# Filler matmuls on TensorE in the setup, first and last attention passes and row-phase start, to keep its clock warm

A Trainium2 kernel in raw Bass, reviewed for correctness before it was run.

## The reference

~~~python
import numpy as np
import jax
import jax.numpy as jnp
def _softmax(x, axis=-1):
    return jax.nn.softmax(x, axis=axis)
def _gelu(x):
    return jax.nn.gelu(x, approximate=True)
def _silu(x):
    return jax.nn.silu(x)
def _sigmoid(x):
    return jax.nn.sigmoid(x)
def _layernorm(x, axis=-1, eps=1e-05):
    m = jnp.mean(x, axis=axis, keepdims=True)
    v = jnp.var(x, axis=axis, keepdims=True)
    return (x - m) / jnp.sqrt(v + eps)
def _scatter_add(tgt, idx, src, axis=0):
    return tgt.at[idx].add(src)
def _segment_sum(src, seg, n):
    return jax.ops.segment_sum(src, seg, n)
kernel_name = 'mk_flamingo_gated_d2_seqx_r4_1fc200'
def setup_inputs(seed: int=0):
    np.random.seed(seed)
    _w = jnp.asarray
    def _rec_inputs():
        import jax
        import jax.numpy as jnp
        _rk = jax.random.key(seed)
        x = -0.0002928 + 1 * jax.random.normal(jax.random.fold_in(_rk, 1), (32, 256, 256), jnp.float32)
        _lenS = 256 - jax.random.randint(jax.random.fold_in(_rk, 7), (32,), 0, max(1, 256 // 4) + 1, jnp.int32)
        _lenS2 = 120 - jax.random.randint(jax.random.fold_in(_rk, 8), (32,), 0, max(1, 120 // 4) + 1, jnp.int32)
        _ctx_2048P = jax.random.normal(jax.random.fold_in(_rk, 11), (32, 16, 512), jnp.float32)
        _ctx_2048c = jax.random.dirichlet(jax.random.fold_in(_rk, 511), 0.3 * jnp.ones((16,), jnp.float32), (32, 120))
        _ctx_2048t = jnp.einsum('bsk,bkd->bsd', _ctx_2048c, _ctx_2048P)
        _ctx_2048t = _ctx_2048t * jax.lax.rsqrt(jnp.mean(jnp.square(_ctx_2048t)) + 1e-12) * 0.953939
        ctx_2048 = -0.000514642 + 1.00011 * (_ctx_2048t + 0.3 * jax.random.normal(jax.random.fold_in(_rk, 611), (32, 120, 512), jnp.float32))
        _validS = jnp.arange(256)[None, :] < _lenS[:, None]
        _validS2 = jnp.arange(120)[None, :] < _lenS2[:, None]
        _causal = jnp.tril(jnp.ones((256, 256), dtype=bool))
        mask_BxS2_if0 = jnp.where(jnp.ones((32, 120), dtype=bool), 4, 0).astype(jnp.int32)
        _g = jax.random.normal(jax.random.fold_in(_rk, 9001), (2, 2), jnp.float32)
        _g = jnp.sign(_g) * jnp.maximum(jnp.abs(_g), 1.0) + (_g == 0) * 1.0
        g_xattn = _g[0]
        g_ffn = _g[1]
        return (x, ctx_2048, mask_BxS2_if0, g_xattn, g_ffn)
    x, ctx_2048, mask_BxS2_if0, g_xattn, g_ffn = _rec_inputs()
    def _L0_xattn_setup():
        import jax, jax.numpy as jnp
        import numpy as np
        NUM_HEADS = 16
        key = jax.random.key(seed)
        ks = jax.random.split(key, 5)
        dim = 256
        B, N, N_c = (4, 256, 64)
        x = jax.random.normal(ks[0], (B, N, dim), dtype=jnp.float32)
        context = jax.random.normal(ks[1], (B, N_c, 2 * dim), dtype=jnp.float32)
        w_qkv = jax.random.normal(ks[2], (3 * dim, dim), dtype=jnp.float32) * 0.02
        w_proj = jax.random.normal(ks[3], (dim, dim), dtype=jnp.float32) * 0.02
        b_proj = jax.random.normal(ks[4], (dim,), dtype=jnp.float32) * 0.02
        return {'x': x, 'context': context, 'w_qkv': w_qkv, 'w_proj': w_proj, 'b_proj': b_proj}
    _L0_xattn_all = _L0_xattn_setup()
    _L0_xattn_in = {k: v for k, v in _L0_xattn_all.items() if k in ('w_qkv', 'w_proj', 'b_proj')}
    del _L0_xattn_all
    def _L0_ffn_setup():
        import jax, jax.numpy as jnp
        import numpy as np
        IN_FEATURES = 256
        OUT_FEATURES = 256
        B, S = (8, 1024)
        key = jax.random.key(seed)
        kx, kw = jax.random.split(key)
        x = jax.random.normal(kx, (B, S, IN_FEATURES), dtype=jnp.float32)
        weight = jax.random.normal(kw, (OUT_FEATURES, IN_FEATURES), dtype=jnp.float32) * 0.1
        bias = jnp.zeros((OUT_FEATURES,), dtype=jnp.float32)
        return {'x': x, 'weight': weight, 'bias': bias}
    _L0_ffn_all = _L0_ffn_setup()
    _L0_ffn_in = {k: v for k, v in _L0_ffn_all.items() if k in ('weight', 'bias')}
    del _L0_ffn_all
    def _L1_xattn_setup():
        import jax, jax.numpy as jnp
        import numpy as np
        B, L, P = (4, 1024, 256)
        D_MODEL = 256
        D_GLOBAL = 512
        HEADDIM = 32
        EPSILON = 0.001
        RMS_EPS = 1e-05
        def rmsnorm(x, g, eps=RMS_EPS):
            var = jnp.mean(jnp.square(x), axis=-1, keepdims=True)
            return x * jax.lax.rsqrt(var + eps) * g
        def _hnet_depool(h, h_patch_full, patch_lens):
            h_patch = h_patch_full[..., :D_MODEL]
            bsz, plen = (h_patch.shape[0], h_patch.shape[1])
            seqlen = h.shape[1]
            logp = jnp.full((bsz, plen), -EPSILON, dtype=jnp.float32)
            bidx = jnp.cumsum(patch_lens, axis=1) - 1
            boundary_mask = jnp.zeros((bsz, seqlen), dtype=jnp.int32)
            boundary_mask = boundary_mask.at[jnp.arange(bsz)[:, None], bidx].set(1)
            dt = (-jnp.log(-jnp.expm1(logp))).astype(h_patch.dtype)
            x = h_patch / dt[..., None]
            n_heads = D_MODEL // HEADDIM
            A = -jnp.ones((n_heads,), dtype=jnp.float32)
            bcoef = jnp.exp(logp).astype(h_patch.dtype)
            x4 = x.reshape(bsz, plen, n_heads, HEADDIM)
            a = jnp.exp(dt[:, :, None] * A[None, None, :])
            u = (dt * bcoef)[:, :, None, None] * x4
            a_b = jnp.broadcast_to(a[..., None], u.shape)
            def comb(lft, rgt):
                aL, uL = lft
                aR, uR = rgt
                return (aL * aR, uL * aR + uR)
            _, s = jax.lax.associative_scan(comb, (a_b, u), axis=1)
            depool = s.reshape(bsz, plen, D_MODEL)
            plug = jnp.clip(jnp.cumsum(boundary_mask, axis=1) - 1, 0, plen - 1)
            depool_out = depool[jnp.arange(bsz)[:, None], plug]
            return depool_out + h
        key = jax.random.key(seed)
        k1, k2, k3, k4 = jax.random.split(key, 4)
        embeds = jax.random.normal(k1, (B, L, D_MODEL), dtype=jnp.float32)
        patch_embeds = jax.random.normal(k2, (B, P, D_GLOBAL), dtype=jnp.float32)
        patch_lens = jnp.full((B, P), L // P, dtype=jnp.int64)
        W_in = jax.random.normal(k3, (D_MODEL, D_MODEL), dtype=jnp.float32) * 0.02
        b_in = jnp.zeros((D_MODEL,), dtype=jnp.float32)
        g_res = jnp.ones((D_MODEL,), dtype=jnp.float32)
        g_init = jnp.ones((D_GLOBAL,), dtype=jnp.float32)
        return {'embeds': embeds, 'patch_embeds': patch_embeds, 'patch_lens': patch_lens, 'W_in': W_in, 'b_in': b_in, 'g_res': g_res, 'g_init': g_init}
    _L1_xattn_all = _L1_xattn_setup()
    _L1_xattn_in = {k: v for k, v in _L1_xattn_all.items() if k in ('W_in', 'b_in', 'g_res', 'g_init')}
    del _L1_xattn_all
    def _L1_ffn_setup():
        import jax, jax.numpy as jnp
        import numpy as np
        INT8_MAX = 127.0
        def _absmax_scale(x, axes):
            amax = jnp.max(jnp.abs(x), axis=axes, keepdims=True)
            return jnp.maximum(amax, 1e-12) / INT8_MAX
        key = jax.random.key(seed)
        k1, k2 = jax.random.split(key)
        lhs = jax.random.normal(k1, (4, 2048, 256), dtype=jnp.float32)
        rhs = jax.random.normal(k2, (256, 256), dtype=jnp.float32)
        return {'lhs': lhs, 'rhs': rhs}
    _L1_ffn_all = _L1_ffn_setup()
    _L1_ffn_in = {k: v for k, v in _L1_ffn_all.items() if k in ('rhs',)}
    del _L1_ffn_all
    return {'x': x, 'ctx_2048': ctx_2048, 'mask_BxS2_if0': mask_BxS2_if0, 'g_xattn': g_xattn, 'g_ffn': g_ffn, 'L0_xattn_w_qkv': _L0_xattn_in['w_qkv'], 'L0_xattn_w_proj': _L0_xattn_in['w_proj'], 'L0_xattn_b_proj': _L0_xattn_in['b_proj'], 'L0_ffn_weight': _L0_ffn_in['weight'], 'L0_ffn_bias': _L0_ffn_in['bias'], 'L1_xattn_W_in': _L1_xattn_in['W_in'], 'L1_xattn_b_in': _L1_xattn_in['b_in'], 'L1_xattn_g_res': _L1_xattn_in['g_res'], 'L1_xattn_g_init': _L1_xattn_in['g_init'], 'L1_ffn_rhs': _L1_ffn_in['rhs']}
def reference(x, ctx_2048, mask_BxS2_if0, g_xattn, g_ffn, L0_xattn_w_qkv, L0_xattn_w_proj, L0_xattn_b_proj, L0_ffn_weight, L0_ffn_bias, L1_xattn_W_in, L1_xattn_b_in, L1_xattn_g_res, L1_xattn_g_init, L1_ffn_rhs):
    import jax
    import jax.numpy as jnp
    def _L0_xattn_ref(x, context, w_qkv, w_proj, b_proj):
        import jax, jax.numpy as jnp
        import numpy as np
        NUM_HEADS = 16
        B, N, C = x.shape
        H = NUM_HEADS
        D = C // H
        scale = D ** (-0.5)
        qkv = (x @ w_qkv.T).reshape(B, N, 3, H, D).transpose(2, 0, 3, 1, 4)
        q, k, v = (qkv[0], qkv[1], qkv[2])
        N_c = context.shape[1]
        kv = context.reshape(B, N_c, 2, H, D).transpose(2, 0, 3, 1, 4)
        extra_k, extra_v = (kv[0], kv[1])
        k = jnp.concatenate([extra_k, k], axis=2)
        v = jnp.concatenate([extra_v, v], axis=2)
        dtype = q.dtype
        attn = jnp.einsum('bhnd,bhmd->bhnm', q * scale, k).astype(jnp.float32)
        attn = jax.nn.softmax(attn, axis=-1).astype(dtype)
        out = jnp.einsum('bhnm,bhmd->bhnd', attn, v)
        out = out.transpose(0, 2, 1, 3).reshape(B, N, C)
        return out @ w_proj.T + b_proj
    def _L0_ffn_ref(x, weight, bias):
        import jax, jax.numpy as jnp
        import numpy as np
        IN_FEATURES = 256
        OUT_FEATURES = 256
        B, S = (8, 1024)
        w_scale = jnp.mean(jnp.abs(weight))
        q_weight = jnp.sign(weight) * (jnp.abs(weight) > 0.5 * w_scale).astype(weight.dtype)
        i_scale = jnp.max(jnp.abs(x)) / 127.0
        q_input = jnp.clip(jnp.round(x / i_scale), -128.0, 127.0)
        out = jnp.einsum('bsk,ok->bso', q_input, q_weight) * w_scale * i_scale
        out = out + bias
        return out
    def _L1_xattn_ref(embeds, patch_embeds, patch_lens, W_in, b_in, g_res, g_init):
        import jax, jax.numpy as jnp
        import numpy as np
        B, L, P = (4, 1024, 256)
        D_MODEL = 256
        D_GLOBAL = 512
        HEADDIM = 32
        EPSILON = 0.001
        RMS_EPS = 1e-05
        def rmsnorm(x, g, eps=RMS_EPS):
            var = jnp.mean(jnp.square(x), axis=-1, keepdims=True)
            return x * jax.lax.rsqrt(var + eps) * g
        def _hnet_depool(h, h_patch_full, patch_lens):
            h_patch = h_patch_full[..., :D_MODEL]
            bsz, plen = (h_patch.shape[0], h_patch.shape[1])
            seqlen = h.shape[1]
            logp = jnp.full((bsz, plen), -EPSILON, dtype=jnp.float32)
            bidx = jnp.cumsum(patch_lens, axis=1) - 1
            boundary_mask = jnp.zeros((bsz, seqlen), dtype=jnp.int32)
            boundary_mask = boundary_mask.at[jnp.arange(bsz)[:, None], bidx].set(1)
            dt = (-jnp.log(-jnp.expm1(logp))).astype(h_patch.dtype)
            x = h_patch / dt[..., None]
            n_heads = D_MODEL // HEADDIM
            A = -jnp.ones((n_heads,), dtype=jnp.float32)
            bcoef = jnp.exp(logp).astype(h_patch.dtype)
            x4 = x.reshape(bsz, plen, n_heads, HEADDIM)
            a = jnp.exp(dt[:, :, None] * A[None, None, :])
            u = (dt * bcoef)[:, :, None, None] * x4
            a_b = jnp.broadcast_to(a[..., None], u.shape)
            def comb(lft, rgt):
                aL, uL = lft
                aR, uR = rgt
                return (aL * aR, uL * aR + uR)
            _, s = jax.lax.associative_scan(comb, (a_b, u), axis=1)
            depool = s.reshape(bsz, plen, D_MODEL)
            plug = jnp.clip(jnp.cumsum(boundary_mask, axis=1) - 1, 0, plen - 1)
            depool_out = depool[jnp.arange(bsz)[:, None], plug]
            return depool_out + h
        h = rmsnorm(embeds, g_res)
        h = jnp.einsum('bld,ed->ble', h, W_in) + b_in
        h_patch = rmsnorm(patch_embeds, g_init)
        return _hnet_depool(h, h_patch, patch_lens)
    def _L1_ffn_ref(lhs, rhs):
        import jax, jax.numpy as jnp
        import numpy as np
        INT8_MAX = 127.0
        def _absmax_scale(x, axes):
            amax = jnp.max(jnp.abs(x), axis=axes, keepdims=True)
            return jnp.maximum(amax, 1e-12) / INT8_MAX
        lhs_scale = _absmax_scale(lhs, (2,))
        rhs_scale = _absmax_scale(rhs, (0,))
        q_lhs = jnp.clip(jnp.round(lhs / lhs_scale), -INT8_MAX, INT8_MAX).astype(jnp.int8)
        q_rhs = jnp.clip(jnp.round(rhs / rhs_scale), -INT8_MAX, INT8_MAX).astype(jnp.int8)
        acc = jax.lax.dot_general(q_lhs, q_rhs, (((2,), (0,)), ((), ())), preferred_element_type=jnp.int32)
        return acc.astype(jnp.float32) * lhs_scale * rhs_scale
    x = x + jnp.tanh(g_xattn[0]) * _L0_xattn_ref(_layernorm(x, axis=-1), ctx_2048, L0_xattn_w_qkv, L0_xattn_w_proj, L0_xattn_b_proj)
    x = x + jnp.tanh(g_ffn[0]) * _L0_ffn_ref(_layernorm(x, axis=-1), L0_ffn_weight, L0_ffn_bias)
    x = x + jnp.tanh(g_xattn[1]) * _L1_xattn_ref(_layernorm(x, axis=-1), ctx_2048, mask_BxS2_if0, L1_xattn_W_in, L1_xattn_b_in, L1_xattn_g_res, L1_xattn_g_init)
    x = x + jnp.tanh(g_ffn[1]) * _L1_ffn_ref(_layernorm(x, axis=-1), L1_ffn_rhs)
    return x
_drawn_inputs = setup_inputs
def setup_inputs(seed=0):
    import zlib
    import numpy as np
    out = dict(_drawn_inputs(seed))
    spreads = {'g_ffn': (-1.0, 0.2),
     'L0_ffn_bias': (0.0, 0.1),
     'L1_xattn_b_in': (0.0, 0.1),
     'L1_xattn_g_res': (1.0, 0.2),
     'L1_xattn_g_init': (1.0, 0.2)}
    factors = {'L0_xattn_w_qkv': 5.187, 'L0_xattn_b_proj': 4.045}
    for name, (base, spread) in spreads.items():
        noise = np.random.default_rng([zlib.crc32(name.encode()), seed]).standard_normal(out[name].shape)
        drawn = base * np.exp(spread * noise) if base else spread * noise
        out[name] = jnp.asarray(drawn.astype(out[name].dtype))
    for name, factor in factors.items():
        out[name] = (out[name] * factor).astype(out[name].dtype)
    return out
~~~

## The kernel before

This version passed the check below.

Parts that the change does not touch are left out, as marked.

~~~python
import math
from contextlib import ExitStack
import concourse.bass as bass
from concourse import mybir
F32 = mybir.dt.float32
BF16 = mybir.dt.bfloat16
I32 = mybir.dt.int32
ALU = mybir.AluOpType
ACT = mybir.ActivationFunctionType
AX = mybir.AxisListType
def flamingo_two_layers(
    nc: bass.Bass,
    x: bass.AP,
    ctx_2048: bass.AP,
    patch_lens: bass.AP,
    g_xattn: bass.AP,
    g_ffn: bass.AP,
    w_qkv: bass.AP,
    w_proj: bass.AP,
    b_proj: bass.AP,
    w_ternary: bass.AP,
    b_ternary: bass.AP,
# ... lines 23 to 28 left out
):
    NB, S, C = x.shape
    NP, CC = ctx_2048.shape[1:]
    P = 128
    T = S // P
    KT = C // P
    H = 16
    D = C // H
    HU = H // 2
    KEYS = S + NP
    KEYP = 3 * P
    NKT = KEYP // P
    FC = S + KEYS
    SLOTS = 6
    KR = SLOTS * D
    KM = KR + 3
    VW = 32
    HG = 4
    NG = H // HG
    HS = NG * NKT * 2
    SR = 3
    PR = 12
    assert HS % SR == 0 and HS % PR == 0 and H * T % HS == 8
    SCALE = D ** -0.5
    LN_EPS = 1e-5
    RMS_EPS = 1e-5
    ROUND = 1.5 * 2.0 ** 23
    FAR = 16.0
    DT = -math.log(-math.expm1(-0.001))
    BCOEF = math.exp(-0.001)
    assert (S, C, T, KT) == (256, 256, 2, 2) and NP <= P and CC == 2 * C
    Q_PART = [0, 0, 1, 1, 0, 2]
    K_PART = [0, 1, 0, 1, 2, 0]
    powers_dram = nc.dram_tensor("powers", (NB, NP, S), F32, kind="Internal").ap()
    plug_dram = nc.dram_tensor("plugs", (NB, S), F32, kind="Internal").ap()
    input_dram = nc.dram_tensor("recurrence_input", (NB, NP, C), F32, kind="Internal").ap()
    x_rows = x.rearrange("b (t p) c -> b p t c", p=P)
    out_rows = out.rearrange("b (t p) c -> b p t c", p=P)
    with ExitStack() as ctx:
        def sb(name, shape, dt=F32):
            return ctx.enter_context(nc.sbuf_tensor(name, shape, dt))
        def ps(name, shape, dt=F32):
            return ctx.enter_context(nc.psum_tensor(name, shape, dt))
        def sem(name):
            return ctx.enter_context(nc.semaphore(name))
# ... lines 74 to 76 left out
        ones = sb("ones", [P, P])
        onesb = sb("onesb", [P, P], BF16)
        ones2 = sb("ones2", [P, S])
        mhalf = sb("mhalf", [P, NB * T])
# ... lines 81 to 132 left out
        u_in = sb("u_in", [P, 2, C])
        st_ps = [ps(f"st_ps{i}", [P, 512]) for i in range(SR)]
        ms_ps = [ps(f"ms_ps{i}", [P, 512]) for i in range(2)]
        pv_ps = ps("pv_ps", [P, 512])
        misc = ps("misc", [P, 512])
# ... lines 138 to 155 left out
        KON = 4 * HU * KEYP // 2
        ONES_PAIR = 1.0 + 0x3F80 * 2.0 ** -23
# ... lines 158 to 167 left out
        q3T = bparts[:, 5 * T * C:6 * T * C].rearrange("p (k r) -> p k r", k=KT)
        m1_ps = st_ps[0:2]
        m2_ps = [st_ps[2], aux]
        outb = xn
        mvt = sb("mvt", [P, T, 2])
# ... lines 173 to 259 left out
        def wait(e, semaphore, value):
            if not isinstance(value, int) or value > 0:
                e.wait_ge(semaphore, value)
        def own_wait(e, semaphore, value):
            e.wait_ge(semaphore, value)
            e.sem_inc(s_waits)
        def splits(B, m):
            return 0 if isinstance(B, int) and B * 2 + m == 0 else (B * 2 + m - 1) * 4
        def live(b):
            return not isinstance(b, int) or 0 <= b < NB
        JOBS = {
            "xT": (0, 1, 1, 2), "q": (0, 2, 4, 2), "k": (0, 8, 4, 2), "proj": (0, 14, 4, -1), "v": (0, 20, 4, 1),
# ... lines 272 to 274 left out
        AT = {
# ... lines 276 to 279 left out
        FIRST, LAST = -3, NB
        HOTS = 4
        HOT0 = HS - 1 - NB // HOTS
        LOOP0, LOOP1 = 2, NB - 6
        def job_no(b, name):
            bank, at = JOBS[name][:2]
            mine = [(u, off) for m, u, _, off in JOBS.values() if m == bank]
            if isinstance(b, int):
                n = sum(live(i + off) for i in range(FIRST, b) for _, off in mine)
                return n + sum(live(b + off) for u, off in mine if u < at)
            return (b - LOOP0) * len(mine) + job_no(LOOP0, name)
        def wait_full(e, b, name):
            e.wait_ge(s_full[JOBS[name][0]], job_no(b, name) + 1)
        def wait_taken(e, b, name):
            e.wait_ge(s_free[JOBS[name][0]], job_no(b, name) + 1)
        def own_wait_full(e, b, name):
            own_wait(e, s_full[JOBS[name][0]], job_no(b, name) + 1)
        def own_wait_taken(e, b, name):
            own_wait(e, s_free[JOBS[name][0]], job_no(b, name) + 1)
        def maxima_of(u):
            counts = [1, 1, 2, 1, 2, 1] * NG
            for j in range(sum(counts[:u]), sum(counts[:u + 1])):
                yield (0, 12 + j // T, j % T) if j < 4 * T else (1, j // T - 4, j % T)
        def iterations(e, body, setup={}):
            for b in range(FIRST, LOOP0):
                body(b // 2, b % 2)
                if b in setup:
                    setup[b]()
            with e.Fori(LOOP0 // 2, LOOP1 // 2) as i:
                body(i, 0)
                body(i, 1)
            for b in range(LOOP1, LAST + 1):
                body(b // 2, b % 2)
        N_IDENT = 4
        N_IOTA = 17
        N_SEL = 20
        N_V = 22
        N_CONST = 24
        N_W = 5
        N_ROW = 3
        ROW_DONE = 17
        STACK = 2 * SLOTS * 16
        block = ctx.enter_context(nc.Block())
        def sync_attention(sp):
            sp.dma_start(st_qkv, w_qkv.rearrange("(o p) c -> p o c", p=P)).then_inc(d_qkv, 16)
            for dst, src in ((gates[:, 0:2], g_xattn.partition_broadcast(P)), (gates[:, 2:4], g_ffn.partition_broadcast(P))):
                sp.dma_start(dst, src).then_inc(d_gate, 16)
            sp.dma_start(cx[0:NP, 0, :], ctx_2048[0]).then_inc(d_cx[0], 16)
            sp.dma_start(xs[:, 1, :, :], x_rows[1]).then_inc(d_x[1], 16)
            for dst, src in (
                (bias_p[:, :], b_proj.partition_broadcast(P)),
                (bias_0[:, :], b_ternary.partition_broadcast(P)),
                (ginit[:, :], g_init[0:C].partition_broadcast(P)),
            ):
                sp.dma_start(dst, src).then_inc(d_bias, 16)
            sp.dma_start(st_proj, w_proj.rearrange("(o p) c -> p o c", p=P)).then_inc(d_proj, 16)
            for dst, src in (
                (lens_i[:, :], patch_lens),
                (u_in[NP:NP + 1, 0, :], b_in.rearrange("(o c) -> o c", o=1)),
                (u_in[NP:NP + 1, 1, :], b_in.rearrange("(o c) -> o c", o=1)),
            ):
                sp.dma_start(dst, src).then_inc(d_w, 16)
            for k in range(KT):
                sp.dma_start(gres_c[:, k:k + 1], g_res[k * P:(k + 1) * P].rearrange("(p o) -> p o", o=1)).then_inc(d_w, 16)
            sp.dma_start(cx[0:NP, 1, :], ctx_2048[1]).then_inc(d_cx[1], 16)
            def stack(B, par, m):
                r = 2 * par + m
                U = B * 2 + m
                wait(sp, s_st, (U - 3) * (HS // 2))
                for part, steps in ((0, 1), (1, 3), (2, 4)):
                    if isinstance(B, int) and B == 0 and m == 1:
                        sp.wait_ge(s_split0, steps)
                    else:
                        sp.wait_ge(s_split, splits(B, m) + steps)
                    for slot in range(SLOTS):
# ... lines 355 to 359 left out
            def body(i, par):
                b, opp = i * 2 + par, 1 - par
                if isinstance(b, int) and b == NB - 1:
                    sp.wait_ge(s_st, (NB - 1) * HS)
                    for dst, src in ((st_in, w_in), (st_w1, w_int8), (st_w0, w_ternary)):
# ... lines 365 to 371 left out
                if live(b + 1):
                    own_wait(sp, s_u, (b + 1) * 4 + 4)
                    sp.dma_start(input_dram[b + 1], u_in[0:NP, opp, :]).then_inc(d_dep[opp], 16)
                if isinstance(b, int) and b == 0:
                    sp.wait_ge(s_plugs, 3)
                    sp.dma_start(plug_dram, plugs).then_inc(d_plugs, 16)
# ... lines 378 to 397 left out
        def pool_attention(pool):
# ... lines 399 to 405 left out
            pool.memset(ones2[:, :], 1.0).then_inc(s_const, 1)
            pool.memset(onesb[:, :], 1.0).then_inc(s_const, 1)
            for c, value in enumerate((128.0 - ROUND, -ROUND, -128.0)):
                pool.memset(cst[:, c:c + 1], value).then_inc(s_const, 1)
# ... lines 410 to 432 left out
            def split_neg(B, m, b):
# ... lines 434 to 436 left out
                if live(B - 1):
                    own_wait_full(pool, b - 1, "neg1" if m else "neg0")
                pool.tensor_scalar(negp[:, m, :, 0, :], f, 1.0, 0.0, ALU.mult, ALU.add).then_inc(s_negc, 1)
                own_wait(pool, s_negc, c + 1)
# ... lines 441 to 460 left out
            def body(i, par):
# ... lines 462 to 464 left out
                if live(b + 1):
                    B = b + 1
# ... lines 467 to 477 left out
                if live(b + 3):
                    B = b + 3
                    own_wait(pool, s_stat0, (B + 1) * 4)
                    pool.tensor_scalar(rn0[:, 0, :], mv0[:, :, 1], 1.0, LN_EPS, ALU.mult, ALU.add).then_inc(s_rn0, 1)
                    pool.wait_ge(s_rn0, B * 3 + 1)
                    if live(B - 1):
                        pool.wait_ge(s_xn, B * 2)
                    pool.tensor_tensor(rn0[:, 1, :], rn0[:, 0, :], mhalf[:, 0:T], ALU.pow).then_inc(s_rn0, 1)
                    pool.wait_ge(s_rn0, B * 3 + 2)
                    pool.tensor_tensor(rn0[:, 2, :], rn0[:, 1, :], mv0[:, :, 0], ALU.mult).then_inc(s_rn0, 1)
                if live(b + 2):
                    split(b, 0, i, par, opp)
                if live(b + 3):
                    B = b + 3
                    pool.wait_ge(s_xn, B * 2 + 2)
                    if isinstance(b, int) and B == 0:
                        pool.wait_ge(s_bias, 3)
                    for t in range(T):
                        pool.tensor_tensor(xs[:, B, t, :], xs[:, B, t, :], bias_p[:, :], ALU.add).then_inc(s_xb, 1)
                if live(b + 1):
                    split_neg(b + 1, 0, b)
                if live(b):
                    own_wait(pool, d_plug[par], i * 16 + 16)
                    pool.tensor_scalar(plug[0:NP, par, :], plug[0:NP, par, :], 0.0, iota_n[0:NP, :], ALU.add, ALU.add).then_inc(s_dist, 1)
                if live(b + 2) and live(b + 1):
                    split(b, 1, i, par, opp)
                if live(b - 1):
                    own_wait(pool, s_x1, (b - 1) * 6 + 4)
                    pool.tensor_copy(mv1[:, bass.ds((b - 1) * T, T), :], mvt[:, :, :]).then_inc(s_std, 1)
                    pool.tensor_scalar(rs[:, :], mvt[:, :, 1], 1.0, LN_EPS, ALU.mult, ALU.add).then_inc(s_std, 1)
                    own_wait(pool, s_std, (b - 1) * 3 + 2)
                    pool.tensor_tensor(rs1[:, bass.ds((b - 1) * T, T)], rs[:, :], mhalf[:, 0:T], ALU.pow).then_inc(s_std, 1)
            iterations(pool, body, {-3: values_pad, -2: keys_pad})
        def tensor_attention(pe):
            pe.wait_ge(s_const, N_IDENT)
            pe.wait_ge(d_qkv, 16)
            for k in range(KT):
                for o in range(3 * C // P):
                    bank, at = (st_ps[k], o) if o < 4 else (st_ps[2], k * 2 + o - 4)
                    mm = pe.transpose(bank[:, at * P:(at + 1) * P], st_qkv[:, o, k * P:(k + 1) * P], ident[:, :])
            mm.then_inc(s_set_pe, 1)
            def setup():
                pe.wait_ge(d_proj, 16)
                for k in range(KT):
                    for o in range(C // P):
                        mm = pe.transpose(pv_ps[:, k * C + o * P:k * C + (o + 1) * P], st_proj[:, o, k * P:(k + 1) * P], ident[:, :])
                mm.then_inc(s_set_pe, 1)
                pe.wait_ge(s_ends, 4)
                pe.transpose(st_ps[0][0:NP, 0:NB], ends[:, :], ident[0:NB, 0:NB]).then_inc(s_set_pe, 1)
            def row_weights(u):
                if u == 7:
                    pe.wait_ge(d_row, N_ROW * 16)
                    pe.wait_ge(s_red, NB * H * T)
                    for bank, src in ((ms_ps[0], st_in), (ms_ps[1], st_w1)):
                        for k in range(KT):
                            for o in range(C // P):
                                mm = pe.transpose(bank[:, k * C + o * P:k * C + (o + 1) * P], src[:, o, k * P:(k + 1) * P], ident[:, :])
                        mm.then_inc(s_row_pe, 1)
                if u == 11:
                    pe.wait_ge(s_row, 2)
                    pe.matmul(ms_ps[0][:, 0:1], ones[:, :], small[:, 0:1], start=True, stop=True).then_inc(s_row_pe, 1)
                if u == 16:
                    pe.wait_ge(s_row, 9)
                    for o in range(C // P):
                        mm = pe.matmul(ms_ps[0][:, C + o * P:C + (o + 1) * P], ones[:, :], st_tmp[:, o, 0:P], start=True, stop=True)
                    mm.then_inc(s_row_pe, 1)
                if u == 22:
                    pe.wait_ge(s_row, 15)
                    for half_, wb in ((0, w0b), (1, w1b)):
                        for o in range(C // P):
                            for k in range(KT):
                                at = half_ * KT * C + k * C + o * P
                                mm = pe.transpose(ms_ps[1][:, :].bitcast(BF16)[:, at:at + P], wb[:, o, k * P:(k + 1) * P], identb[:, :])
                    mm.then_inc(s_row_pe, 1)
            def body(i, par):
                b, opp = i * 2 + par, 1 - par
                def scores_t(u):
# ... lines 555 to 559 left out
                    for j in range(2):
                        h = (g * HG + pair * 2 + j) % HU
                        mm = pe.matmul(st_ps[u % SR][:, j * S:(j + 1) * S], k6[0:KM, r, h, k * P:(k + 1) * P],
                                       q6[0:KM, r, h, :], start=True, stop=True)
                    mm.then_inc(s_st, 1)
                def scores(B, pB, iB, h, t):
# ... lines 566 to 568 left out
                    wait(pe, s_red, (B * H + h) * T + t - 1)
                    pe.matmul(ms_ps[t][:, 0:KEYS], q6[0:KR, r, h % HU, t * P:(t + 1) * P],
                              k6[0:KR, r, h % HU, 0:KEYS], start=True, stop=True).then_inc(s_ms, 1)
                def attend(B, pB, w):
                    g, k = w // NKT, w % NKT
# ... lines 574 to 576 left out
                    if w == 0:
                        wait_taken(pe, B - 1, "v")
                        if isinstance(b, int) and B == 0:
                            pe.wait_ge(s_plugs, 1)
                    rows = P if k < T else NP
                    for j in range(HG):
                        mm = pe.matmul(pv_ps[VW * j:VW * (j + 1), 0:S], v[0:rows, pB, k, HG * g + j, :],
                                       probs[0:rows, (2 * w + j // 2) % PR, j % 2 * S:(j % 2 + 1) * S],
                                       start=(k == 0), stop=(k == NKT - 1), skip_group_check=True)
                    mm.then_inc(s_pv, 1)
                def make(name, part, off):
                    bank, _, parts_of, _ = JOBS[name]
                    if part == 0:
                        wait(pe, s_free[bank], job_no(b, name))
                    x0, x1 = part // KT, part % KT
                    if name == "xT":
# ... lines 593 to 597 left out
                    elif name in ("q", "k"):
# ... lines 599 to 603 left out
                        mm = pe.matmul(misc[:, x0 * S:(x0 + 1) * S], wqkvT[:, x1, at:at + P], xnT[:, par, x1, :],
                                       start=(x1 == 0), stop=(x1 == KT - 1), skip_group_check=True)
                    elif name == "v":
                        mm = pe.matmul(misc[:, x0 * C:(x0 + 1) * C], xnT[:, opp, x1, x0 * P:(x0 + 1) * P],
                                       wqkvT[:, x1, 2 * C:3 * C], start=(x1 == 0), stop=(x1 == KT - 1), skip_group_check=True)
                    elif name == "proj":
                        if part == 0:
                            wait_taken(pe, b, "aT")
                        mm = pe.matmul(misc[:, x0 * C:(x0 + 1) * C], attnT[:, x1, x0 * P:(x0 + 1) * P],
                                       wprojT[:, x1, :], start=(x1 == 0), stop=(x1 == KT - 1), skip_group_check=True)
                    elif name == "kcT":
                        pe.wait_ge(s_cxp, b + 3)
                        for m in range(2):
                            mm = pe.transpose(aux[:, m * P:m * P + NP], cxp[0:NP, m * P:(m + 1) * P], ident[0:NP, 0:NP])
                    elif name in ("neg0", "neg1"):
                        m = int(name[3])
                        pe.wait_ge(s_negc, ((b + off) * 2 + m) * 4 + 4)
                        for t in range(T):
                            mm = pe.transpose(aux[:, :].bitcast(BF16)[0:3 * HU, t * P:(t + 1) * P],
                                              negp[:, m, t, :, :].rearrange("p a h -> p (a h)"), identb[:, :])
                    elif name[0] == "o":
                        g = int(name[1])
                        pe.wait_ge(s_oT, (b + off) * NG + g + 1)
                        for t in range(T):
                            mm = pe.transpose(aux[:, t * P:(t + 1) * P], oT[:, t * P:(t + 1) * P], ident[:, :])
                    elif name == "aT":
                        wait_taken(pe, b, "o3")
                        for t in range(T):
                            for k in range(KT):
                                mm = pe.transpose(aux[:, k * S + t * P:k * S + (t + 1) * P],
                                                  attn[:, t, k * P:(k + 1) * P], ident[:, :])
                    if part == parts_of - 1:
                        mm.then_inc(s_full[bank], 1)
                def all_scores(which):
                    for nxt, h, t in which:
                        if nxt and live(b + 1):
                            scores(b + 1, opp, i + (par + 1) // 2, h, t)
                        elif not nxt and live(b):
                            scores(b, par, i, h, t)
                for u in range(HS):
                    first, *others = maxima_of(u)
                    if live(b):
                        scores_t(u)
                    all_scores([first])
                    for name, (_, at, n, off) in JOBS.items():
                        if at <= u < at + n and live(b + off):
                            make(name, u - at, off)
                    if u == 1 and live(b - 1):
                        for k in range(NKT):
                            attend(b - 1, opp, (NG - 1) * NKT + k)
                    elif u % (2 * NKT) == 1 and u > 1 and live(b):
                        for k in range(NKT):
                            attend(b, par, (u // (2 * NKT) - 1) * NKT + k)
                    all_scores(others)
                    if isinstance(b, int) and b == -1 and u >= HOT0 + 1:
                        if u == HOT0 + 1:
                            pe.wait_ge(s_wproj, 1)
                            pe.wait_ge(s_const, N_SEL)
                        pe.wait_ge(s_hots, (u - HOT0) * HOTS)
                        for j in range((u - HOT0 - 1) * HOTS, (u - HOT0) * HOTS):
                            mm = pe.matmul(pv_ps[0:NB, 0:S], sel[0:NP, NB - j:2 * NB - j], hots[0:NP, j, :],
                                           start=(j == 0), stop=(j == NB - 1), skip_group_check=True)
                        if u == HS - 1:
                            mm.then_inc(s_bound, 1)
                    if isinstance(b, int) and b == NB - 1:
                        row_weights(u)
            def padded():
                pe.wait_ge(s_k6, 1)
                pe.wait_ge(s_const, N_CONST)
            iterations(pe, body, {-2: setup, -1: padded})
        def vector_attention(dve):
            dve.memset(k6_ones[:, 0:KON // 2], ONES_PAIR).then_inc(s_k6, 1)
            def weights_qkv():
                dve.wait_ge(s_set_pe, 1)
                for k in range(KT):
                    for a in range(4):
                        dve.tensor_copy(wqkvT[:, k, a * P:(a + 1) * P].rearrange("p (d h) -> p d h", h=HU),
                                        st_ps[k][:, a * P:(a + 1) * P].rearrange("p (h d) -> p d h", d=D))
                    ins = dve.tensor_copy(wqkvT[:, k, 2 * C:], st_ps[2][:, k * C:(k + 1) * C])
                ins.then_inc(s_wqkv, 1)
                dve.wait_ge(s_set_a, 1)
# ... lines 685 to 688 left out
            def setup():
# ... lines 690 to 710 left out
                dve.wait_ge(s_set_pe, 3)
                dve.tensor_copy(endsT[0:NP, :], st_ps[0][0:NP, 0:NB]).then_inc(s_ends, 1)
                dve.wait_ge(s_ends, 5)
            def boundaries(u):
# ... lines 715 to 720 left out
                if u == 2:
                    dve.wait_ge(s_plugs, 2)
                    dve.tensor_scalar(plugs, steps[:, 1, :], 0.0, float(NP - 1), ALU.max, ALU.min).then_inc(s_plugs, 1)
            w1t = ms_ps[1][:, :].rearrange("p (k c) -> p k c", c=C)
            def row_weights(u):
                if u == 9:
                    dve.wait_ge(s_row_pe, 1)
                    for k in range(KT):
                        ins = dve.tensor_scalar(winT[:, k, :], ms_ps[0][:, k * C:(k + 1) * C], gres_c[:, k:k + 1], None, ALU.mult)
                    ins.then_inc(s_row, 1)
                if u == 10:
                    dve.tensor_reduce(small[:, 0:1], st_w0, AX.XY, ALU.add, apply_absolute_value=True).then_inc(s_row, 1)
                if u == 11:
                    dve.wait_ge(s_row_pe, 2)
                    dve.tensor_reduce(small[:, 2:4], w1t, AX.X, ALU.max, apply_absolute_value=True).then_inc(s_row, 1)
                if u == 12:
                    dve.wait_ge(s_row, 3)
# ... lines 738 to 740 left out
                    dve.wait_ge(s_row_pe, 3)
                    dve.tensor_scalar(small[:, 1:2], ms_ps[0][:, 0:1], 1.0 / (C * C), None, ALU.mult).then_inc(s_row, 1)
                    dve.wait_ge(s_row, 6)
                    dve.tensor_scalar(small[:, 6:7], small[:, 1:2], 0.5, None, ALU.mult).then_inc(s_row, 1)
# ... lines 745 to 766 left out
                if u == 20:
                    dve.wait_ge(s_row_pe, 4)
                    dve.tensor_scalar(w1s[:, :], ms_ps[0][:, C:2 * C], tg[:, 3:4], None, ALU.mult).then_inc(s_row, 1)
                if u == HS - 1:
                    dve.wait_ge(s_row_pe, 5)
                    w01 = ms_ps[1][:, :].bitcast(BF16)
                    dve.tensor_copy(w0T[:, :, :], w01[:, 0:KT * C].rearrange("p (k c) -> p k c", c=C))
                    dve.tensor_copy(w1q[:, :, :], w01[:, KT * C:2 * KT * C].rearrange("p (k c) -> p k c", c=C)).then_inc(s_row, 1)
            def body(i, par):
                b, opp = i * 2 + par, 1 - par
                def maximum(B, h, t):
# ... lines 778 to 780 left out
                    dve.wait_ge(s_ms, (B * H + h) * T + t + 1)
                    dve.tensor_reduce(neg[:, m, t, h % HU:h % HU + 1], ms_ps[t][:, 0:KEYS], AX.X, ALU.max,
                                      negate=True).then_inc(s_red, 1)
                def normalise(B, g):
                    wait_full(dve, b, f"o{g}")
# ... lines 786 to 797 left out
                for u in range(HS):
# ... lines 799 to 831 left out
                    if u == AT["mn"] and live(b - 2):
                        dve.tensor_reduce(mn1[:, bass.ds((b - 2) * T, T)], xs[:, b - 2, :, :], AX.X, ALU.min).then_inc(s_x1, 1)
                    if isinstance(b, int) and b == LAST and u == HS - 1:
                        dve.tensor_reduce(mx1[:, bass.ds((b - 1) * T, T)], xs[:, b - 1, :, :], AX.X, ALU.max).then_inc(s_x1, 1)
                        dve.tensor_reduce(mn1[:, bass.ds((b - 1) * T, T)], xs[:, b - 1, :, :], AX.X, ALU.min).then_inc(s_x1, 1)
                    if u == AT["gath"] and live(b):
# ... lines 838 to 840 left out
                        dve.scalar_tensor_tensor(gath[0:NP, par, :], plug[0:NP, par, :], -FAR, plug[0:NP, par, :],
                                                 ALU.mult, ALU.max).then_inc(s_plug, 1)
                    if isinstance(b, int) and b == -1 and HOT0 <= u < HS - 1:
                        for j in range((u - HOT0) * HOTS, (u - HOT0 + 1) * HOTS):
                            dve.tensor_scalar(hots[0:NP, j, :], iota_s[0:NP, :], endsT[0:NP, j:j + 1], None,
                                              ALU.is_equal).then_inc(s_hots, 1)
                    if isinstance(b, int) and b == 0 and u < 3:
                        boundaries(u)
                    if isinstance(b, int) and b == NB - 1:
                        row_weights(u)
                    maxima(others)
            iterations(dve, body, {-3: weights_qkv, -2: setup})
        def scalar_attention(act):
# ... lines 854 to 858 left out
            def body(i, par):
                b, opp = i * 2 + par, 1 - par
                def exp(u):
                    act.wait_ge(s_st, b * HS + u + 1)
                    wait(act, s_pv, b * (HS // 2) + (u - PR) // 2 + 1)
                    act.activation(probs[:, u % PR, :], st_ps[u % SR][:, :], ACT.Exp).then_inc(s_exp, 1)
                def neg_rows(B, iB, pB, m):
                    wait_full(act, b, f"neg{m}")
# ... lines 867 to 869 left out
                def copy_o(B, g):
                    act.wait_ge(s_pv, (B * NG + g + 1) * NKT)
                    if not (isinstance(b, int) and B * NG + g == 0):
                        wait_full(act, b - (g == 3), f"o{(g - 1) % NG}")
                    act.copy(oT[:, :], pv_ps[:, 0:S]).then_inc(s_oT, 1)
                for u in range(HS):
# ... lines 876 to 890 left out
                    if u == AT["kc"] and live(b + 2):
                        wait_full(act, b, "kcT")
                        if live(b + 1):
                            act.wait_ge(s_split, splits(b + 2, 0))
                            if isinstance(b, int) and b == -1:
                                act.wait_ge(s_split0, 4)
                        act.copy(qk[:, :, 2 * S:FC], aux[:, 0:2 * P].rearrange("p (m r) -> p m r", m=2)[:, :, 0:NP]).then_inc(s_free[1], 1)
# ... lines 898 to 910 left out
                    if u == AT["xn"] and live(b + 3):
                        B = b + 3
# ... lines 913 to 940 left out
            iterations(act, body, {-1: staged})
        ROUND0, MM0, UPD0, NORM1, MM1, UPD1, NORM3, QUANT, MM2, SCALED, FINAL = 1, 2, 3, 4, 5, 6, 7, 8, 9, 10, 11
        ROW_PEEL = 12
        LOAD = 4
# ... lines 945 to 952 left out
        def half(i, par, off):
            return i + (par - off) // 2, (par - off) % 2
        tq_ps, t3_ps = ms_ps
        def sync_rows(sp):
            for q in d_dep + d_pow:
# ... lines 958 to 973 left out
        def pool_rows(pool):
            pool.wait_ge(s_glob, 13)
            def body(i, par):
                n = i * 2 + par
                if live(n - FINAL):
                    B, (h, q) = n - FINAL, half(i, par, FINAL)
                    pool.wait_ge(r_p, (B + 1) * T)
                    if live(B - 2):
                        pool.wait_ge(d_out[q], h * 16)
                    for t in range(T):
                        pool.tensor_tensor(outb[:, q, t, :], xs[:, B, t, :], prod[q][:, t, :], ALU.add).then_inc(r_out, 1)
                if live(n - ROUND0):
                    B = n - ROUND0
                    pool.wait_ge(r_y, (B + 1) * T)
                    for t in range(T):
                        pool.tensor_tensor(xs[:, B, t, :], xs[:, B, t, :], bias_0[:, :], ALU.add).then_inc(r_b0, 1)
                if live(n - UPD0) or live(n - UPD1):
                    c = (n - UPD0) * 5
                    if live(n - UPD0):
                        own_wait(pool, r_x2, (n - UPD0 + 1) * 5)
                    if live(n - UPD1):
                        own_wait(pool, r_x3, (n - UPD1 + 1) * 5)
                    if live(n - NORM1):
                        own_wait(pool, r_yx, (n - NORM1 + 1) * T)
                    if live(n - NORM3):
                        own_wait(pool, r_y3, (n - NORM3 + 1) * T)
                    pool.tensor_scalar(rn23[:, 2, 0, :], mv23[:, 0, :, 1], 1.0 + RMS_EPS, RMS_EPS * LN_EPS, ALU.mult, ALU.add).then_inc(r_n, 1)
                    pool.tensor_scalar(rn23[:, 2, 1, :], mv23[:, 1, :, 1], 1.0, LN_EPS, ALU.mult, ALU.add).then_inc(r_n, 1)
                    pool.tensor_scalar(rn23[:, 3, :, :], mv23[:, :, :, 0], -1.0, 0.0, ALU.mult, ALU.add).then_inc(r_n, 1)
                    pool.wait_ge(r_n, c + 3)
                    pool.tensor_tensor(rn23[:, 0, :, :], rn23[:, 2, :, :],
                                       mhalf[:, 0:2 * T].rearrange("p (m t) -> p m t", t=T), ALU.pow).then_inc(r_n, 1)
                    pool.wait_ge(r_n, c + 4)
                    pool.tensor_tensor(rn23[:, 1, :, :], rn23[:, 0, :, :], rn23[:, 3, :, :], ALU.mult).then_inc(r_n, 1)
            row_iterations(pool, body)
        def tensor_rows(pe):
            pe.wait_ge(s_glob, 5)
            pe.transpose(misc[0:1, 0:P], am1[:, 0:1], ident[:, :]).then_inc(s_glob, 1)
            pe.wait_ge(s_glob, 7)
            pe.matmul(misc[:, P:P + 1], ones[0:1, :], row1[:, 0:1], start=True, stop=True).then_inc(s_glob, 1)
            pe.wait_ge(s_glob, 13)
            pe.wait_ge(s_row, ROW_DONE)
            def body(i, par):
                n = i * 2 + par
                def transposes(bank, rows, identity, done):
                    for t in range(T):
                        for k in range(KT):
                            mm = pe.transpose(bank[:, k * S + t * P:k * S + (t + 1) * P], rows[:, t, k * P:(k + 1) * P], identity[:, :])
                    mm.then_inc(done, 1)
                def product(bank, rowsT, w, done):
                    for t in range(T):
                        for k in range(KT):
                            mm = pe.matmul(bank[:, t * C:(t + 1) * C], rowsT[:, k, t * P:(t + 1) * P], w[:, k, :],
                                           start=(k == 0), stop=(k == KT - 1))
                    mm.then_inc(done, 1)
                if live(n - MM1):
                    B, q = n - MM1, half(i, par, MM1)[1]
                    pe.wait_ge(r_yx, (B + 1) * T)
                    wait(pe, r_cx, B)
                    transposes(pv_ps, yx[q], ident, r_tx)
                if live(n - MM0):
                    B, q = n - MM0, half(i, par, MM0)[1]
                    pe.wait_ge(r_q, B + 1)
                    wait(pe, r_cq, B)
                    transposes(tq_ps, yq[q], ident, r_tq)
                if live(n - MM2):
                    B, q = n - MM2, half(i, par, MM2)[1]
                    pe.wait_ge(r_q3, (B + 1) * 4)
                    wait(pe, r_c3, B)
                    transposes(t3_ps, y3[q], ident, r_t3)
                if live(n - MM1):
                    B, q = n - MM1, half(i, par, MM1)[1]
                    pe.wait_ge(r_cx, B + 1)
                    wait(pe, r_x3, (B - 1) * 5)
                    pe.wait_ge(d_in[q], half(i, par, MM1)[0] * 32 + 32)
                    for t in range(T):
                        for k in range(KT):
                            pe.matmul(m1_ps[q][:, t * C:(t + 1) * C], yxT[:, k, t * P:(t + 1) * P], winT[:, k, :],
                                      start=(k == 0), stop=False)
                        mm = pe.matmul(m1_ps[q][:, t * C:(t + 1) * C], gath[0:NP + 1, q, t * P:(t + 1) * P],
                                       u_in[0:NP + 1, q, :], start=False, stop=True)
                    mm.then_inc(r_m1, 1)
                if live(n - MM0):
                    B = n - MM0
                    pe.wait_ge(r_cq, B + 1)
                    if live(B - 1):
                        pe.wait_ge(r_x2, (B - 1) * 5 + 1)
                    product(misc, qqT, w0T, r_m0)
                if live(n - MM2):
                    B, q = n - MM2, half(i, par, MM2)[1]
                    pe.wait_ge(r_c3, B + 1)
                    wait(pe, r_p, (B - 1) * T)
                    product(m2_ps[q], q3T, w1q, r_m2)
            row_iterations(pe, body)
        def vector_rows(dve):
# ... lines 1069 to 1090 left out
            def body(i, par):
# ... lines 1092 to 1112 left out
                if has_q:
                    Bq, qq_ = n - QUANT, half(i, par, QUANT)[1]
                    cq, y = Bq * 4, y3[qq_]
                    dve.wait_ge(r_y3, (Bq + 1) * T)
                    dve.tensor_reduce(am3[:, 0, :], y, AX.X, ALU.max, apply_absolute_value=True).then_inc(r_q3, 1)
                if has_0:
                    own_wait(dve, r_x2, B0 * 5 + 1)
# ... lines 1120 to 1151 left out
        def scalar_rows(act):
            act.wait_ge(s_glob, 13)
            def body(i, par):
                n = i * 2 + par
                if live(n - MM1):
                    B = n - MM1
# ... lines 1158 to 1160 left out
                if live(n - MM0):
                    B = n - MM0
# ... lines 1163 to 1166 left out
                if live(n - MM2):
                    B = n - MM2
# ... lines 1169 to 1216 left out
_INS = ["x", "ctx_2048", "mask_BxS2_if0", "g_xattn", "g_ffn", "L0_xattn_w_qkv", "L0_xattn_w_proj", "L0_xattn_b_proj",
        "L0_ffn_weight", "L0_ffn_bias", "L1_xattn_W_in", "L1_xattn_b_in", "L1_xattn_g_res", "L1_xattn_g_init",
        "L1_ffn_rhs"]
def kernel(**inputs):
# ... lines 1221 to 1225 left out
    for name in _INS:
        a = np.ascontiguousarray(inputs[name])
        arrays[f"in_{name}"] = a
        args.append(nc.dram_tensor(f"in_{name}", a.shape, mybir.dt.from_np(a.dtype), kind="ExternalInput").ap())
    shape = inputs["x"].shape
    args.append(nc.dram_tensor("out_dram", shape, F32, kind="ExternalOutput").ap())
# ... lines 1232 to 1234 left out
~~~

## The change

The change fills stretches where TensorE would sit waiting with dummy bf16 matmuls of ones, so that the array's activity monitor keeps the clock at full rate when real work arrives. A helper `busy` writes a whole 512-column PSUM bank from `onesb`, with no semaphore. It uses a bank the kernel does not need at that moment: `ms_ps[0]` before the first scores, `st_ps[2]` afterwards. The filler sits before the waits on weights, in the passes b = -2, -1 and LAST, and in the peeled start of the row phase.

~~~diff
--- before.py
+++ after.py
@@ -309,9 +309,9 @@
                 body(i, 0)
                 body(i, 1)
             for b in range(LOOP1, LAST + 1):
                 body(b // 2, b % 2)
-        N_IDENT = 4
+        N_ONES = 7
         N_IOTA = 17
         N_SEL = 20
         N_V = 22
         N_CONST = 24
@@ -507,17 +507,24 @@
                     pool.tensor_scalar(rs[:, :], mvt[:, :, 1], 1.0, LN_EPS, ALU.mult, ALU.add).then_inc(s_std, 1)
                     own_wait(pool, s_std, (b - 1) * 3 + 2)
                     pool.tensor_tensor(rs1[:, bass.ds((b - 1) * T, T)], rs[:, :], mhalf[:, 0:T], ALU.pow).then_inc(s_std, 1)
             iterations(pool, body, {-3: values_pad, -2: keys_pad})
+        def busy(pe, bank, n):
+            for _ in range(n):
+                pe.matmul(bank[:, :].rearrange("p (r c) -> p r c", c=P), onesb[:, :], onesb[:, :].unsqueeze(1).broadcast_to([P, 4, P]),
+                          start=True, stop=True)
         def tensor_attention(pe):
-            pe.wait_ge(s_const, N_IDENT)
+            pe.wait_ge(s_const, N_ONES)
+            busy(pe, ms_ps[0], 8)
             pe.wait_ge(d_qkv, 16)
             for k in range(KT):
                 for o in range(3 * C // P):
                     bank, at = (st_ps[k], o) if o < 4 else (st_ps[2], k * 2 + o - 4)
                     mm = pe.transpose(bank[:, at * P:(at + 1) * P], st_qkv[:, o, k * P:(k + 1) * P], ident[:, :])
             mm.then_inc(s_set_pe, 1)
+            busy(pe, ms_ps[0], 2)
             def setup():
+                busy(pe, ms_ps[0], 5)
                 pe.wait_ge(d_proj, 16)
                 for k in range(KT):
                     for o in range(C // P):
                         mm = pe.transpose(pv_ps[:, k * C + o * P:k * C + (o + 1) * P], st_proj[:, o, k * P:(k + 1) * P], ident[:, :])
@@ -641,8 +648,14 @@
                         elif not nxt and live(b):
                             scores(b, par, i, h, t)
                 for u in range(HS):
                     first, *others = maxima_of(u)
+                    if isinstance(b, int) and b == -2 and u in (1, 2, 8):
+                        busy(pe, ms_ps[0], 3)
+                    if isinstance(b, int) and b == -1:
+                        busy(pe, ms_ps[0] if u < 5 else st_ps[2], 16 if u == 5 else 2)
+                    if isinstance(b, int) and b == LAST and u in (1, 4, 6, 14):
+                        busy(pe, st_ps[2], 4)
                     if live(b):
                         scores_t(u)
                     all_scores([first])
                     for name, (_, at, n, off) in JOBS.items():
@@ -1006,13 +1019,17 @@
                     pool.wait_ge(r_n, c + 4)
                     pool.tensor_tensor(rn23[:, 1, :, :], rn23[:, 0, :, :], rn23[:, 3, :, :], ALU.mult).then_inc(r_n, 1)
             row_iterations(pool, body)
         def tensor_rows(pe):
+            busy(pe, st_ps[2], 24)
             pe.wait_ge(s_glob, 5)
             pe.transpose(misc[0:1, 0:P], am1[:, 0:1], ident[:, :]).then_inc(s_glob, 1)
+            busy(pe, st_ps[2], 2)
             pe.wait_ge(s_glob, 7)
             pe.matmul(misc[:, P:P + 1], ones[0:1, :], row1[:, 0:1], start=True, stop=True).then_inc(s_glob, 1)
+            busy(pe, st_ps[2], 8)
             pe.wait_ge(s_glob, 13)
+            busy(pe, st_ps[2], 8)
             pe.wait_ge(s_row, ROW_DONE)
             def body(i, par):
                 n = i * 2 + par
                 def transposes(bank, rows, identity, done):
@@ -1025,8 +1042,10 @@
                         for k in range(KT):
                             mm = pe.matmul(bank[:, t * C:(t + 1) * C], rowsT[:, k, t * P:(t + 1) * P], w[:, k, :],
                                            start=(k == 0), stop=(k == KT - 1))
                     mm.then_inc(done, 1)
+                if isinstance(n, int) and n < MM2:
+                    busy(pe, st_ps[2], 4)
                 if live(n - MM1):
                     B, q = n - MM1, half(i, par, MM1)[1]
                     pe.wait_ge(r_yx, (B + 1) * T)
                     wait(pe, r_cx, B)
~~~

## The check

The check is the build for the chip, then a run in the instruction-level simulator with its race detector on. The run must end, and the outputs must be finite and agree with the reference within bounds. The ways it can end:

A. it passes
B. a data race: two accesses to the same memory (SBUF, PSUM or DRAM) that nothing orders, a PSUM bank conflict among them
C. a semaphore race: a wait that different increments can meet, or an increment or clear that is not ordered with a wait and can change what the wait sees
D. deadlock or hang: instructions wait on each other for ever, whether the build finds the cycle, the simulator stops, or the run times out
E. NaN or inf turns up in an output or on the way
F. wrong values: finite, but they differ from the reference by more than the check allows
G. a read of memory that was never written or still holds another tile's data, or an access out of bounds
H. the build refuses the kernel: no space, an operand or instruction that the hardware rules do not allow, or a check of the builder such as low-precision accumulation
I. the chip stops the program with an error

## The review, before the run

The Trainium skill's page "TensorE: Matmul & The Clock Gate" supports the aim: the array drops to half rate after an idle window of about 3.4 µs. The filler results are never read. The whole risk is which bank each one overwrites and whether its last reader has finished. `busy` waits on nothing, so only earlier waits in the PE stream can protect a bank.

**Startup.** `onesb` is the second memset after the omitted Pool lines. `N_ONES = 7` covers it if those lines make at most five increments. That fits `N_IDENT = 4` plus a memset of `ones`, but cannot be seen. `ms_ps[0]` has no reader yet. Safe.

**b = -2 and `setup`.** The filler goes to `ms_ps[0]`. No score is live, since `scores` needs `live(b + 1)` or `live(b)`. Safe.

**b = -1.** `maxima_of` has cumulative counts 1, 2, 4, 5, 7, 8, so j = 8 (the first `nxt` score) falls at u = 6. The filler leaves `ms_ps[0]` after u = 4, so it precedes every score. From u = 5 it writes `st_ps[2]`, whose last reader is the DVE copy into `wqkvT`. That copy ends in `s_wqkv`, which PE must have waited for before the q job at b = -2. The one-hot sum accumulates in `pv_ps`, another bank, so its open group is untouched. `scores_t(2)` at b = 0 rewrites `st_ps[2]` later in PE order. Safe.

**b = LAST = 32.** `busy(pe, st_ps[2], 4)` runs at u = 1, 4, 6 and 14. HS = 4·3·2 = 24 and SR = 3, so the last score tile, b = 31 u = 23, lies in `st_ps[23 % 3] = st_ps[2]`. ACT reads it with `act.activation(probs[:, u % PR, :], st_ps[u % SR][:, :], ACT.Exp)`.

What makes PE wait for that read?
- `scores_t(23)` can only wait for the slot's previous user, exp(20).
- At b = 31, `attend` runs at u = 1 (for b - 1 = 30), 7, 13 and 19. The last, w = 8, needs probs tiles 16 and 17.
- After `scores_t(23)`, the score (1, 11, 1) is dead because b + 1 = 32, and the v job is dead too.
- `row_weights` has nothing at u = 23.
- At b = 32 u = 0, the score entry is dead and no visible job runs.
- `attend(31, …, 11)`, which needs tiles 22 and 23, runs at b = 32 u = 1. It stands below the new filler in the same trip, so its wait comes too late.

One escape is possible. The omitted JOBS entry for `o2` could sit at u = 23, with ACT's `copy_o` for g = 2 after exp(23); its `s_oT` wait would then order the read. The filler points 4, 6 and 14 look like the waits of o3, aT and proj. A six-step spacing then puts `o2` at u = 22, before `scores_t(23)`, and the escape fails.

Timing makes the overlap real. When `scores_t(23)` is released, ACT still has exp(21), exp(22) and exp(23) to run. From the skill's ScalarE page, each costs about 186 + 0.833·512 ≈ 610 ns. PE's two 256-column matmuls end far sooner, and the four fillers follow at once. They replace the scores with 128. Even if a run survived the race, exp(128) overflows fp32. The fillers at u = 4, 6 and 14 follow the attends and are safe.

**Row phase.** By then the attends have waited for all exps. `m2_ps[0]` is `st_ps[2]`, but `product` first writes it at n = MM2 = 9, and the peeled filler is limited to `n < MM2`. Safe.

**Counts and shapes.** `busy` increments nothing, so no semaphore total moves. The output is [128, 4, 128] fp32, exactly one bank, and the operand is a step-0 broadcast of `onesb`. `isinstance(b, int)` keeps the filler out of the runtime loop.

**Least trust:** `if isinstance(b, int) and b == LAST and u in (1, 4, 6, 14)`, at u = 1. The bank needs a wait on the last exp first, or the filler must move below the attends.

Chances: A 12%, B 76%, C 1%, D 1%, E 4%, F 2%, G 1%, H 3%, I 0%.

Forecast: B

## The result

The version produced NaN or inf.

~~~text
NonfiniteError: dt.float32@st_ps2_set:[[512, 128], [1, 512]]_acted has 65536 nonfinite elements, 100%
~~~

## The repair

A later version passed the same check. Against the failing version:

~~~diff
--- before.py
+++ after.py
@@ -647,19 +647,19 @@
                             scores(b + 1, opp, i + (par + 1) // 2, h, t)
                         elif not nxt and live(b):
                             scores(b, par, i, h, t)
                 for u in range(HS):
                     first, *others = maxima_of(u)
                     if isinstance(b, int) and b == -2 and u in (1, 2, 8):
                         busy(pe, ms_ps[0], 3)
                     if isinstance(b, int) and b == -1:
                         busy(pe, ms_ps[0] if u < 5 else st_ps[2], 16 if u == 5 else 2)
-                    if isinstance(b, int) and b == LAST and u in (1, 4, 6, 14):
+                    if isinstance(b, int) and b == LAST and u in (2, 4, 6, 14):
                         busy(pe, st_ps[2], 4)
                     if live(b):
                         scores_t(u)
                     all_scores([first])
                     for name, (_, at, n, off) in JOBS.items():
                         if at <= u < at + n and live(b + off):
                             make(name, u - at, off)
                     if u == 1 and live(b - 1):
                         for k in range(NKT):
~~~

## Why

**The fault.** It lies in this line, at u = 1, together with the absence of any wait inside `busy`:

`if isinstance(b, int) and b == LAST and u in (1, 4, 6, 14):`
`busy(pe, st_ps[2], 4)`

With HS = NG·NKT·2 = 4·3·2 = 24 and SR = 3, the last score tile of the last image is u = 23 at b = NB - 1 = 31. It goes to `st_ps[23 % 3]`, which is `st_ps[2]`. ACT reads it with `act.activation(probs[:, u % PR, :], st_ps[u % SR][:, :], ACT.Exp)`.

PE's code order is:
1. `scores_t(23)` in trip b = 31.
2. The trip b = LAST = 32, where `live(b)` is false, so no score tile follows.
3. At u = 1 of that trip, the four fillers into `st_ps[2]`.
4. Lower in the same trip, `attend(b - 1, opp, (NG - 1) * NKT + k)` for k = 0 to 2, that is w = 9, 10 and 11.

The product for w = 11 reads probs tiles 22 and 23, since its index is `(2 * w + j // 2) % PR`. It therefore has to follow the exp of tile 23, and it is the first visible PE work that does. The fillers stand above it, so nothing visible holds them back.

**The arithmetic of the message.** Each filler multiplies ones by ones over 128 partitions, so every element of the bank becomes 128. `act.wait_ge(s_st, b * HS + u + 1)` tells ACT only that the scores were written, and the filler changes no semaphore. ACT then takes exp(128), about 3.9e55, while fp32 ends near 3.4e38.

The result is inf in every element. The tool names `st_ps2`, the whole [128, 512] bank and 65536 = 128·512 elements, 100%. So the whole bank had been replaced before the read took effect.

**The repair.** It changes one number: `u in (2, 4, 6, 14)`. The first filler now comes after the attend block of u = 1 in PE's order. PE cannot reach it until it has passed the wait that covers tile 23, by which time ACT has finished with the bank.

This is a cure by ordering and does not merely silence a check. The filler still writes 128 into `st_ps[2]`, but no later exp reads it. The points 4, 6 and 14 were already behind the attends and are unchanged. So are the fillers at setup, b = -2, b = -1 and in the row phase, and they passed as they stood.

**Not settled.** The wait lines inside `attend` and `scores_t` are left out, so their exact values are inferred from the data the calls need. The message gives no trip or tile number. That it is tile 23 follows from the count and from the one-number repair. The race detector's verdict on the failing version is also unknown, because only the nonfinite stop is shown.

## On a chip

The fault can show there too. Nothing visible orders the filler against ACT's read, so a chip could also take exp of 128 in place of the scores. If the two accesses overlapped in time, the Trainium skill's page "PSUM — Partial Sum Buffer" says that TensorE writing a bank × quadrant while ScalarE reads it raises a collision error and mostly returns wrong data to the reader. This rests on the code and that page; no chip run is shown.

## The review in hindsight

The review found the place and the mechanism: `busy(pe, st_ps[2], 4)` at b = LAST, u = 1, against the exp of tile 23, with the covering attend placed too low. The repair it offered, moving the filler below the attends, is in effect the one made.

It chose B, however, and gave E only 4%. The sentence "Even if a run survived the race, exp(128) overflows fp32." is right about the value; what went wrong is the ranking behind it. That ranking assumed, without support, that the race would be reported before the value was checked.

Its own figures pointed the other way. ACT still had exp(21) and exp(22) to run, at about 610 ns each, while "PE's two 256-column matmuls end far sooner, and the four fillers follow at once". By that account the bank is fully overwritten before ACT starts to read it, so the activation itself yields inf. A missing order with such a value behind it deserved a much larger share for E.

## What to carry to other kernels

Filler work that writes a shared PSUM bank and waits on nothing itself is held behind another engine's earlier access to that bank only by the waits already passed in its own engine's stream. For every place it is inserted, find the bank's last reader and the earlier wait in that stream that proves the reader has finished, and check the bank's next user as well; a wait lower in the same trip does not count. Check the drain trip after the last live item separately, because the producers that normally wait for the slot may be gone there, as here. When forecasting, also work out what the reader would compute from the overwritten value, since a nonfinite result can be what the check reports first.
